# A change to a kernel

A Trainium2 kernel in Tile for eight cores. Each change is traced through the code before it is run; then its result is given, and at the end why.

## The inputs

From the reference program:

~~~python
kernel_name = 'mk_seq_preln_d2_jaxref_r8_ad51bc'
~~~

The reference program's inputs, by name, type and shape, before any split over the cores:

~~~text
L0_attn_x: bfloat16 [2, 1024, 128]
L0_attn_ln_gamma: bfloat16 [128]
L0_attn_ln_beta: bfloat16 [128]
L0_attn_w_qkv: bfloat16 [128, 3072]
L0_attn_w_out: bfloat16 [1024, 128]
L0_ffn_switch_w: bfloat16 [128, 8]
L0_ffn_switch_b: bfloat16 [8]
L0_ffn_w1: bfloat16 [8, 128, 512]
L0_ffn_b1: bfloat16 [8, 512]
L0_ffn_w2: bfloat16 [8, 512, 128]
L0_ffn_b2: bfloat16 [8, 128]
L1_attn_Wq: bfloat16 [128, 128]
L1_attn_bq: bfloat16 [128]
L1_attn_Wk: bfloat16 [128, 128]
L1_attn_bk: bfloat16 [128]
L1_attn_Wv: bfloat16 [128, 128]
L1_attn_bv: bfloat16 [128]
L1_attn_Wo: bfloat16 [128, 128]
L1_attn_bo: bfloat16 [128]
L1_ffn_W_r: bfloat16 [128, 128]
L1_ffn_W_k: bfloat16 [128, 128]
L1_ffn_W_v: bfloat16 [128, 128]
L1_ffn_mu_r: bfloat16 [128]
L1_ffn_mu_k: bfloat16 [128]
~~~

## The kernel

This version passes the check below.

~~~python
import numpy as np
import ml_dtypes
from concourse import mybir, bass
from concourse.libnrt import get_dma_mask_from_physical, logical_to_physical_core_id
ACT = mybir.ActivationFunctionType
ALU = mybir.AluOpType
BF = mybir.dt.bfloat16
F32 = mybir.dt.float32
AX = mybir.AxisListType
POOL = mybir.EngineType.Pool
GROUPS = [list(range(8))]
HALVES = [[0, 1, 2, 3], [4, 5, 6, 7]]
EPS = 1e-5
def input_shard_spec():
    return {"L0_attn_x": ("core_a", None, None)}
def _bf(a):
    return np.ascontiguousarray(a, dtype=np.float32).astype(ml_dtypes.bfloat16)
def _rope_tables():
    inv = 1.0 / 10000.0 ** (np.arange(0, 64, 2, dtype=np.float32) / 64.0)
    pos = np.maximum(np.arange(1024, dtype=np.float32) - 1.0, 0.0)
    ang = inv[:, None] * pos[None, :]
    c, s = np.cos(ang), np.sin(ang)
    cos = np.concatenate([c, c, c, c], 0)
    sin = np.concatenate([-s, s, -s, s], 0)
    return _bf(np.stack([cos, sin], 1))
def _core_consts():
    t = np.zeros((4, 128, 260), np.float32)
    for j in range(4):
        for s in range(4):
            blk = (j + s) % 4
            t[j, :, 32 * s:32 * s + 32] = 1.0 if blk <= j else 0.0
            t[j, :, 128 + 32 * s:128 + 32 * s + 32] = 1.0 if blk <= j - 1 else 0.0
        t[j, :, 256] = 1.0 if j == 3 else 0.0
        t[j, :, 257] = 0.0 if j == 3 else 1.0
        t[j, :, 258] = 0.0 if j == 0 else 1.0
    return _bf(t)
def _consts():
    c = np.zeros((128, 128 + 4 + 128 + 264 + 128), np.float32)
    c[:, 0:128] = np.eye(128)
    for p in range(128):
        c[p, 128 + (p % 32) // 8] = 1.0
    for a in range(4):
        c[:, 132 + 32 * a + 8 * a:132 + 32 * a + 8 * a + 8] = 1.0
    c[:, 260:260 + 231] = 1.0
    c[:, 524:652] = 1.0
    return _bf(c)
def _masks4(src, dsts):
    legal = [get_dma_mask_from_physical(src, d) for d in dsts]
    used, out = 0, [0] * len(dsts)
    for k in sorted(range(len(dsts)), key=lambda i: bin(legal[i]).count("1")):
        free = [e for e in range(16) if (legal[k] & ~used) >> e & 1][:4]
        assert len(free) == 4
        for e in free:
            out[k] |= 1 << e
            used |= 1 << e
    return out
CHUNKS = [(0, 4), (4, 2), (6, 2)]
def kernel(tc, ins, outs):
    nc = tc.nc
    out = outs[0]
    V, S, G, T = nc.vector, nc.scalar, nc.gpsimd, nc.tensor
    x = ins["L0_attn_x"]
    NCH = len(CHUNKS)
    d_rope = nc.inline_tensor(_rope_tables(), name="c_rope")
    d_core = nc.inline_tensor(_core_consts(), name="c_core")
    d_cst = nc.inline_tensor(_consts(), name="c_cst")
    d_idf = nc.inline_tensor(np.eye(128, dtype=np.float32), name="c_idf")
    sb = tc.alloc_tile_pool(name="sb", bufs=1)
    wk = tc.alloc_tile_pool(name="wk", bufs=3)
    psS = tc.alloc_tile_pool(name="psS", bufs=2, space=bass.MemoryType.PSUM)
    psV = tc.alloc_tile_pool(name="psV", bufs=1, space=bass.MemoryType.PSUM)
    psM = tc.alloc_tile_pool(name="psM", bufs=2, space=bass.MemoryType.PSUM)
    def mk(shape, dt, name):
        return sb.tile(shape, dt, name=name)
    def misc(shape, dt=F32):
        return psM.tile(shape, dt, tag="m", name="m")
    S.preload_act_table_set("exp_and_others")
    xa = mk([128, 8, 128], BF, "xa")
    xv = x[0].rearrange("(m p) d -> p m d", p=128)
    nc.sync.dma_start(out=xa[:, 0:4, :], in_=xv[:, 0:4, :])
    nc.scalar.dma_start(out=xa[:, 4:8, :], in_=xv[:, 4:8, :])
    pid = nc.sync.partition_id()
    j = pid % 4
    W = mk([128, 3, 256], BF, "W")
    nc.sync.dma_start(
        out=W[:],
        in_=ins["L0_attn_w_qkv"].rearrange("d (s h c) -> h d s c", s=3, h=4)[bass.ds(j, 1)].squeeze(0),
    )
    cst = mk([128, 652], BF, "cst")
    nc.scalar.dma_start(out=cst[:], in_=d_cst[:, :])
    ident = cst[:, 0:128]
    amask = cst[:, 128:132]
    onesx = cst[:, 132:260]
    ones = cst[:, 524:652]
    gb = mk([128, 2], BF, "gb")
    nc.sync.dma_start(out=gb[:, 0:1], in_=ins["L0_attn_ln_gamma"].rearrange("(d o) -> d o", o=1))
    nc.sync.dma_start(out=gb[:, 1:2], in_=ins["L0_attn_ln_beta"].rearrange("(d o) -> d o", o=1))
    rope = mk([128, 2, 1024], BF, "rope")
    nc.scalar.dma_start(out=rope[:, :, 0:512], in_=d_rope[:, :, 0:512])
    nc.sync.dma_start(out=rope[:, :, 512:1024], in_=d_rope[:, :, 512:1024])
    xov = x[0].rearrange("(m j r) d -> j m r d", m=8, j=4)
    xo = []
    for c, (m0, nm) in enumerate(CHUNKS):
        t = mk([32 * nm, 128], BF, f"xo{c}")
        nc.sync.dma_start(out=t[:], in_=xov[bass.ds(j, 1), m0:m0 + nm].squeeze(0))
        xo.append(t)
    ccst = mk([128, 260], BF, "ccst")
    nc.sync.dma_start(out=ccst[:], in_=d_core[bass.ds(j, 1)].squeeze(0))
    idf = mk([128, 128], F32, "idf")
    nc.sync.dma_start(out=idf[:], in_=d_idf[:, :])
    WO = mk([128, 8, 128], BF, "WO")
    nc.sync.dma_start(out=WO[:], in_=ins["L0_attn_w_out"].rearrange("(k p) d -> p k d", p=128))
    sw = mk([128, 8], BF, "sw")
    nc.sync.dma_start(out=sw[:], in_=ins["L0_ffn_switch_w"][:, :])
    rows = mk([1, 8 + 128], BF, "rows")
    nc.sync.dma_start(out=rows[:, 0:8], in_=ins["L0_ffn_switch_b"].rearrange("(o d) -> o d", o=1))
    nc.sync.dma_start(out=rows[:, 8:136], in_=ins["L1_attn_bo"].rearrange("(o d) -> o d", o=1))
    W1 = mk([128, 8, 512], BF, "W1")
    nc.sync.dma_start(out=W1[:], in_=ins["L0_ffn_w1"].rearrange("e c f -> c e f"))
    B1 = mk([8, 512], BF, "B1")
    nc.sync.dma_start(out=B1[:], in_=ins["L0_ffn_b1"][:, :])
    B2 = mk([8, 128], BF, "B2")
    nc.sync.dma_start(out=B2[:], in_=ins["L0_ffn_b2"][:, :])
    W2 = mk([128, 8, 4, 128], BF, "W2")
    nc.sync.dma_start(
        out=W2[:].rearrange("p e k d -> p (e k) d"),
        in_=ins["L0_ffn_w2"].rearrange("e (k p) d -> p (e k) d", p=128),
    )
    wn = ["L1_attn_Wq", "L1_attn_Wk", "L1_attn_Wv", "L1_attn_Wo", "L1_ffn_W_r", "L1_ffn_W_k", "L1_ffn_W_v"]
    Wraw = mk([128, 7, 128], BF, "Wraw")
    for i, n in enumerate(wn):
        nc.sync.dma_start(out=Wraw[:, i, :], in_=ins[n][:, :])
    cols = mk([128, 5], BF, "cols")
    for i, n in enumerate(["L1_attn_bq", "L1_attn_bk", "L1_attn_bv", "L1_ffn_mu_r", "L1_ffn_mu_k"]):
        nc.sync.dma_start(out=cols[:, i:i + 1], in_=ins[n].rearrange("(d o) -> d o", o=1))
    mhalf = mk([128, 8], F32, "mhalf")
    G.memset(mhalf[:], -0.5)
    VT = mk([128, 8, 4, 65], BF, "VT")
    G.memset(VT[:, :, :, 64:65], 1.0)
    VX = mk([128, 8, 4, 128], BF, "VX")
    V.memset(VX[:], 0.0)
    Wsw = mk([128, 2, 4, 2, 32], BF, "Wsw")
    Wv5 = W[:, 0:2, :].rearrange("p s (h u c) -> p s h u c", h=4, u=2)
    for s in range(2):
        for u in range(2):
            G.tensor_copy(Wsw[:, s, :, u, :], Wv5[:, s, :, 1 - u, :])
    gbf = mk([128, 2], F32, "gbf")
    G.tensor_copy(gbf[:], gb[:])
    xnT = mk([128, 1024], BF, "xnT")
    st = mk([128, 8, 6], F32, "st")
    mv = mk([128, 8, 2], F32, "mv")
    rs = mk([128, 8], F32, "rs")
    vv = mk([128, 8], F32, "vv")
    def ln0(h):
        for m in range(4 * h, 4 * h + 4):
            V.bn_stats(st[:, m, :], xa[:, m, :])
        for m in range(4 * h, 4 * h + 4):
            V.bn_aggr(mv[:, m, :], st[:, m, :])
        V.tensor_scalar(vv[:, 4 * h:4 * h + 4], mv[:, 4 * h:4 * h + 4, 1], 1.0 + EPS, EPS * EPS, ALU.mult, ALU.add)
        G.tensor_tensor(rs[:, 4 * h:4 * h + 4], vv[:, 4 * h:4 * h + 4], mhalf[:, 0:4], ALU.pow)
        pt = misc([128, 4, 128], BF)
        for i in range(4):
            m = 4 * h + i
            xz = wk.tile([128, 128], BF, name="xz")
            e = V if i % 2 == 0 else G
            e.tensor_scalar(xz[:], xa[:, m, :], mv[:, m, 0:1], rs[:, m:m + 1], ALU.subtract, ALU.mult)
            T.transpose(pt[:, i, :], xz[:], ident)
        pf = pt[:].rearrange("p a b -> p (a b)")
        o = 512 * h
        V.tensor_scalar(xnT[:, o:o + 256], pf[:, 0:256], gbf[:, 0:1], gbf[:, 1:2], ALU.mult, ALU.add)
        S.activation(xnT[:, o + 256:o + 512], pf[:, 256:512], ACT.Identity, bias=gbf[:, 1:2], scale=gbf[:, 0:1])
    QT = [mk([128, 1024], BF, f"QT{p}") for p in range(2)]
    KT = [mk([128, 1024], BF, f"KT{p}") for p in range(2)]
    def qk_proj(s, p, h, dst, early=False):
        o = slice(512 * h, 512 * h + 512)
        wa = W[:, s, 128 * p:128 * p + 128]
        wb = Wsw[:, s, 2 * p:2 * p + 2, :, :].rearrange("p h u c -> p (h u c)")
        t1 = wk.tile([128, 2, 512], BF, name="t1")
        if early:
            a = psS.tile([128, 2, 512], F32, name="s")
            T.matmul(a[:, 0, :], wa, xnT[:, o], start=True, stop=True)
            T.matmul(a[:, 1, :], wb, xnT[:, o], start=True, stop=True)
            t0 = wk.tile([128, 2, 512], BF, name="t0")
            for i in range(2):
                S.copy(t0[:, i, :], a[:, i, :])
                V.tensor_mul(t1[:, i, :], t0[:, i, :], rope[:, i, o])
            V.tensor_add(dst[:, o], t1[:, 0, :], t1[:, 1, :])
        else:
            for i, w in enumerate((wa, wb)):
                a = misc([128, 512])
                T.matmul(a[:], w, xnT[:, o], start=True, stop=True)
                V.tensor_mul(t1[:, i, :], a[:], rope[:, i, o])
            G.tensor_add(dst[:, o], t1[:, 0, :], t1[:, 1, :])
    def v_proj(t2_, act=False):
        a = misc([128, 2, 256])
        for i in range(2):
            t = 2 * t2_ + i
            T.matmul(a[:, i, :], xnT[:, 128 * t:128 * t + 128], W[:, 2, :], start=True, stop=True)
        o = VT[:, 2 * t2_:2 * t2_ + 2, :, 0:64]
        i_ = a[:].rearrange("p t (h c) -> p t h c", h=4)
        if act:
            S.copy(o, i_)
        else:
            V.tensor_copy(o, i_)
    ln0(0)
    qk_proj(0, 0, 0, QT[0], early=True)
    qk_proj(1, 0, 0, KT[0], early=True)
    v_proj(0, act=True)
    ln0(1)
    v_proj(1)
    def rest_proj():
        qk_proj(1, 0, 1, KT[0])
        yield
        v_proj(2)
        yield
        v_proj(3)
        yield
        qk_proj(0, 1, 0, QT[1])
        yield
        qk_proj(1, 1, 0, KT[1])
        yield
        qk_proj(1, 1, 1, KT[1])
        yield
        qk_proj(0, 0, 1, QT[0])
        yield
        qk_proj(0, 1, 1, QT[1])
        yield
    WT = mk([128, 7, 128], BF, "WT")
    colf = mk([128, 5], F32, "colf")
    swf = mk([128, 8], F32, "swf")
    onef = mk([1, 128], F32, "onef")
    rowf = mk([1, 136], F32, "rowf")
    iota = mk([128, 8], F32, "iota")
    amf = mk([128, 4], F32, "amf")
    ccf = mk([128, 3], F32, "ccf")
    def consts():
        G.tensor_copy(ccf[:], ccst[:, 256:259])
        G.tensor_copy(amf[:], amask)
        G.tensor_copy(swf[:], sw[:])
        G.memset(onef[:], 1.0)
        G.tensor_copy(rowf[:], rows[:])
        for e in range(8):
            G.memset(iota[:, e:e + 1], float(e))
        yield
        for g0, g1 in ((0, 4), (4, 7)):
            pw = misc([128, 4, 128], BF)
            for i in range(g0, g1):
                T.transpose(pw[:, i - g0, :], Wraw[:, i, :], ident)
            V.tensor_copy(WT[:, g0:g1, :], pw[:, 0:g1 - g0, :])
            yield
        G.tensor_copy(colf[:], cols[:])
        yield
    def group_send(srcs, dst, dst_of):
        with tc.collective(replica_groups=GROUPS, shared_outs=[dst], sems=1, alternate_barrier_sems=True) as cc:
            (r,) = cc.sems
            for arm in tc.SwitchCoreId([POOL], n=128):
                me = arm.logical % 8
                base = arm.logical - me
                g0 = me - me % 4
                phys = [logical_to_physical_core_id(base + g0 + k, node_id_4=arm.node_id_4) for k in range(4)]
                masks = _masks4(arm.pa.phys, phys)
                cc.remote_dma_fused([
                    bass.RemoteDMATransfer(
                        srcs=[bass.Src(srcs(k))],
                        dsts=[bass.Dst(dst_of(me % 4, k), rid=arm.pa.rid, pnc=phys[k] % 8, write_sem=r.sem)],
                        dma_engine_mask=masks[k],
                    )
                    for k in range(4)
                ])
            cc.wait_inc(r, 16, acquire=[dst])
    def layer_norm(xt, n, o):
        s6 = wk.tile([128, 6], F32, name="s6")
        m2 = wk.tile([128, 2], F32, name="m2")
        r1 = wk.tile([128, 1], F32, name="r1")
        ve = wk.tile([128, 1], F32, name="ve")
        V.bn_stats(s6[0:n, :], xt)
        V.bn_aggr(m2[0:n, :], s6[0:n, :])
        V.tensor_scalar(ve[0:n, :], m2[0:n, 1:2], EPS, None, ALU.add)
        G.tensor_tensor(r1[0:n, :], ve[0:n, :], mhalf[0:n, 0:1], ALU.pow)
        V.tensor_scalar(o, xt, m2[0:n, 0:1], r1[0:n, 0:1], ALU.subtract, ALU.mult)
    RC = [[mk([128, 128 * nm], BF, f"R{c}{p}") for p in range(2)] for c, (m0, nm) in enumerate(CHUNKS)]
    def attn_block(c, p):
        m0, nm = CHUNKS[c]
        nq = 128 * nm
        per = 4 // nm
        pv = [psV.tile([128, 4, 65], F32, name=f"pv{a}") for a in range(2)]
        def scores(u):
            s = psS.tile([128, 2, 512], F32, name="s")
            for i in range(per):
                t = per * u + i
                for a in range(2):
                    T.matmul(
                        s[:, a, nq * i:nq * i + nq], KT[p][64 * a:64 * a + 64, 128 * t:128 * t + 128],
                        QT[p][64 * a:64 * a + 64, 128 * m0:128 * m0 + nq],
                        start=True, stop=True, tile_position=(64 * a, 0), skip_group_check=True,
                    )
            pt = wk.tile([128, 2, per, nq], BF, name="pt")
            S.activation(pt[:].rearrange("p a i q -> p a (i q)"), s[:, :, 0:per * nq], ACT.Exp, scale=0.125)
            return pt
        def values(u, pt):
            for i in range(per):
                t = per * u + i
                for a in range(2):
                    for m in range(nm):
                        T.matmul(
                            pv[a][:, m, :], pt[:, a, i, 128 * m:128 * m + 128], VT[:, t, 2 * p + a, :],
                            start=(t == 0 and m == 0), stop=(t == 7), skip_group_check=True,
                        )
        nu = 8 // per
        prev = scores(0)
        for u in range(nu):
            nxt = scores(u + 1) if u + 1 < nu else None
            yield
            values(u, prev)
            prev = nxt
            yield
        cx = wk.tile([128, 4, 2, 64], BF, name="cx")
        for a in range(2):
            rc = wk.tile([128, 4], F32, name="rc")
            V.reciprocal(rc[:, 0:nm], pv[a][:, 0:nm, 64])
            V.tensor_mul(
                cx[:, 0:nm, a, :], pv[a][:, 0:nm, 0:64], rc[:, 0:nm].unsqueeze(2).to_broadcast([128, nm, 64])
            )
        cf = cx[:].rearrange("p m a c -> p (m a c)")
        R = RC[c][p]
        group_send(lambda k: cf[32 * k:32 * k + 32, 0:128 * nm], R[:], lambda me, k: R[32 * me:32 * me + 32, :])
        yield
    x2 = [mk([32 * nm, 128], F32, f"x2{c}") for c, (m0, nm) in enumerate(CHUNKS)]
    pay = [mk([128, 34 * nm], BF, f"pay{c}") for c, (m0, nm) in enumerate(CHUNKS)]
    HT = [mk([128, 4, 34 * nm], BF, f"HT{c}") for c, (m0, nm) in enumerate(CHUNKS)]
    halo_src = mk([128, 2, 9], BF, "halo_src")
    V.memset(halo_src[:, :, 0:1], 0.0)
    def tail(c, idle):
        m0, nm = CHUNKS[c]
        n = 32 * nm
        def evac(o, i, alt):
            if idle and alt:
                S.copy(o, i)
            else:
                V.tensor_copy(o, i)
        po = misc([128, 128])
        k = 0
        for p in range(2):
            pt = misc([128, 4, 128], BF)
            for m in range(nm):
                T.transpose(pt[:, m, :], RC[c][p][:, 128 * m:128 * m + 128], ident)
            ct = wk.tile([128, 4, 4, 32], BF, name="ct")
            V.tensor_copy(
                ct[:, :, 0:nm, :].rearrange("p h m r -> p m h r"),
                pt[:, 0:nm, :].rearrange("p m (h r) -> p m h r", h=4),
            )
            for hg in range(4):
                T.matmul(
                    po[0:n, :], ct[:, hg, 0:nm, :].rearrange("p m r -> p (m r)"), WO[:, 2 * hg + p, :],
                    start=(k == 0), stop=(k == 7), skip_group_check=True,
                )
                k += 1
            yield
        x1 = wk.tile([128, 128], F32, name="x1")[0:n, :]
        V.tensor_add(x1, po[0:n, :], xo[c][:])
        tt = wk.tile([128, 128], F32, name="tt")[0:n, :]
        layer_norm(x1, n, tt)
        tb = wk.tile([128, 128], BF, name="tb")[0:n, :]
        G.tensor_copy(tb, tt)
        yield
        ptf = misc([128, 128])
        T.transpose(ptf[:, 0:n], tt, idf[0:n, 0:n])
        tTf = wk.tile([128, 128], F32, name="tTf")
        V.tensor_copy(tTf[:, 0:n], ptf[:, 0:n])
        pl = misc([128, 8])
        T.matmul(pl[0:n, :], tTf[:, 0:n], swf[:], start=True, stop=False)
        T.matmul(pl[0:n, :], onef[:, 0:n], rowf[:, 0:8], start=False, stop=True)
        lg = wk.tile([128, 8], F32, name="lg")[0:n, :]
        V.tensor_copy(lg, pl[0:n, :])
        mx = wk.tile([128, 8], F32, name="mx")[0:n, :]
        ix = wk.tile([128, 8], mybir.dt.uint32, name="ix")[0:n, :]
        V.max_with_indices(mx, ix, lg)
        ixf = wk.tile([128, 1], F32, name="ixf")[0:n, :]
        V.tensor_copy(ixf, ix[:, 0:1])
        mask = wk.tile([128, 8], BF, name="mask")[0:n, :]
        V.tensor_scalar(mask, iota[0:n, :], ixf, None, ALU.is_equal)
        yield
        dm = wk.tile([128, 8, 128], BF, name="dm")
        te = wk.tile([128, 8, 128], BF, name="te")
        for h in range(2):
            e0 = slice(4 * h, 4 * h + 4)
            V.tensor_mul(
                dm[0:n, e0, 0:n], ident[0:n, 0:n].unsqueeze(1).to_broadcast([n, 4, n]),
                mask[:, e0].unsqueeze(2).to_broadcast([n, 4, n]),
            )
            pe = misc([128, 4, 128])
            T.matmul(pe[:, :, 0:n], tb, dm[0:n, e0, 0:n], start=True, stop=True)
            evac(te[:, e0, 0:n], pe[:, :, 0:n], h == 0)
        nm_ = wk.tile([128, 1], F32, name="nm")[0:n, :]
        G.tensor_scalar(nm_, mx[:, 0:1], -1.0, None, ALU.mult)
        ex = wk.tile([128, 8], F32, name="ex")[0:n, :]
        den = wk.tile([128, 1], F32, name="den")[0:n, :]
        S.activation(ex, lg, ACT.Exp, bias=nm_, accum_out=den)
        gate = wk.tile([128, 1], F32, name="gate")[0:n, :]
        V.reciprocal(gate, den)
        gm = wk.tile([128, 8], F32, name="gm")[0:n, :]
        G.tensor_scalar(gm, mask, gate, 0.5, ALU.mult, ALU.mult)
        pm = misc([8, 128], BF)
        T.transpose(pm[:, 0:n], mask, ident[0:n, 0:n])
        mT = wk.tile([8, 128], BF, name="mT")[:, 0:n]
        V.tensor_copy(mT, pm[:, 0:n])
        yield
        pb = misc([128, 128])
        T.matmul(pb[0:n, :], mT, B2[:], start=True, stop=True)
        xc = x2[c][:]
        V.scalar_tensor_tensor(xc, pb[0:n, :], gate, x1, ALU.mult, ALU.add)
        gl = wk.tile([128, 4, 128], BF, name="gl")
        for h in range(2):
            ph = misc([128, 2, 128])
            for f2 in range(2):
                f = 2 * h + f2
                for e in range(8):
                    T.matmul(
                        ph[:, f2, 0:n], W1[:, e, 128 * f:128 * f + 128], te[:, e, 0:n], start=(e == 0), stop=False
                    )
                T.matmul(ph[:, f2, 0:n], B1[:, 128 * f:128 * f + 128], mT, start=False, stop=True)
                if f2 == 0:
                    yield
            xh = wk.tile([128, 2, 128], BF, name="xh")[:, :, 0:n]
            evac(xh, ph[:, :, 0:n], True)
            sq = wk.tile([128, 2, 128], BF, name="sq")[:, :, 0:n]
            V.tensor_mul(sq, xh, xh)
            V.tensor_scalar(sq, sq, 0.044715, 1.0, ALU.mult, ALU.add)
            V.tensor_mul(sq, sq, xh)
            th = wk.tile([128, 2, 128], BF, name="th")[:, :, 0:n]
            S.activation(th, sq, ACT.Tanh, scale=0.7978845608028654)
            V.scalar_tensor_tensor(gl[:, 2 * h:2 * h + 2, 0:n], th, 1.0, xh, ALU.add, ALU.mult)
            yield
        for h in range(2):
            py = misc([128, 4, 128])
            for f in range(4):
                T.matmul(
                    py[0:n].rearrange("p e d -> p (e d)"), gl[:, f, 0:n], W2[:, 4 * h:4 * h + 4, f, :],
                    start=(f == 0), stop=(f == 3),
                )
            for e in range(4):
                V.scalar_tensor_tensor(xc, py[0:n, e, :], gm[:, 4 * h + e:4 * h + e + 1], xc, ALU.mult, ALU.add)
            yield
        x2b = wk.tile([128, 128], BF, name="x2b")[0:n, :]
        G.tensor_copy(x2b, xc)
        h2 = wk.tile([128, 128], BF, name="h2")[0:n, :]
        layer_norm(xc, n, h2)
        pt = misc([128, 2, 128], BF)
        T.transpose(pt[:, 1, 0:n], x2b, ident[0:n, 0:n])
        T.transpose(pt[:, 0, 0:n], h2, ident[0:n, 0:n])
        pc = pay[c]
        hl = halo_src[:, :, m0 + 1:m0 + nm + 1]
        V.tensor_copy(hl, pt[:, :, 0:n].rearrange("p u (m r) -> p u m r", r=32)[:, :, :, 31])
        hs = wk.tile([128, 2, 4], F32, name="hs")[:, :, 0:nm]
        V.tensor_scalar(hs, halo_src[:, :, m0:m0 + nm], ccf[:, 0:1], None, ALU.mult)
        V.scalar_tensor_tensor(
            pc[:, n:n + 2 * nm].rearrange("p (u m) -> p u m", u=2), hl, ccf[:, 1:2], hs, ALU.mult, ALU.add
        )
        evac(pc[:, 0:n], pt[:, 0, 0:n], True)
        yield
        H = HT[c]
        group_send(lambda k: pc[:], H[:], lambda me, k: H[:, (me - k) % 4, :])
        yield
    Q4 = [mk([128, 4, 33 * nm], BF, f"Q4{c}") for c, (m0, nm) in enumerate(CHUNKS)]
    K1 = mk([128, 8, 128], BF, "K1")
    KA = mk([128, 8, 128], BF, "KA")
    KB = mk([128, 8, 128], BF, "KB")
    VM = mk([128, 8, 128], BF, "VM")
    VXv = VX[:].rearrange("p t a (g b d) -> p t a g b d", g=4, b=4)
    def prep(c, idle):
        m0, nm = CHUNKS[c]
        n = 32 * nm
        H = HT[c]
        ms = slice(m0, m0 + nm)
        pk = misc([128, 4, 128])
        T.matmul(pk[:, :, 0:n], WT[:, 1, :], H[:, :, 0:n], start=True, stop=True)
        ko = K1[:, ms, :].rearrange("p m (s r) -> p s m r", s=4)
        ki = pk[:, :, 0:n].rearrange("p s (m r) -> p s m r", r=32)
        if idle:
            S.activation(ko[:, 0:2], ki[:, 0:2], ACT.Identity, bias=colf[:, 1:2])
            V.tensor_scalar(ko[:, 2:4], ki[:, 2:4], colf[:, 1:2], None, ALU.add)
        else:
            V.tensor_scalar(ko, ki, colf[:, 1:2], None, ALU.add)
        yield
        pq = misc([128, 4, 33])
        T.matmul(pq[:, 0:nm, 1:33], WT[:, 0, :], H[:, 0, 0:n], start=True, stop=True, skip_group_check=True)
        T.matmul(pq[:, 0:nm, 0], WT[:, 0, :], H[:, 3, n:n + nm], start=True, stop=True, skip_group_check=True)
        for a in range(4):
            V.tensor_scalar(
                Q4[c][:, a, :], pq[:, 0:nm, :].rearrange("p m r -> p (m r)"), colf[:, 0:1], amf[:, a:a + 1],
                ALU.add, ALU.mult,
            )
        yield
        V.tensor_mul(KA[:, ms, :], K1[:, ms, :], ccst[:, 0:128].unsqueeze(1).to_broadcast([128, nm, 128]))
        (V if idle else G).tensor_mul(
            KB[:, ms, :], K1[:, ms, :], ccst[:, 128:256].unsqueeze(1).to_broadcast([128, nm, 128])
        )
        yield
        pvv = misc([128, 4, 128])
        for m in range(nm):
            for s in range(4):
                T.matmul(
                    pvv[32 * s:32 * s + 32, m, :], H[:, s, 32 * m:32 * m + 32], WT[:, 2, :],
                    start=True, stop=True, tile_position=(0, 32 * s), skip_group_check=True,
                )
        if idle:
            S.copy(VM[:, ms, :], pvv[:, 0:nm, :])
        else:
            V.tensor_copy(VM[:, ms, :], pvv[:, 0:nm, :])
        Vv = VM[:, ms, :].rearrange("p t (g a d) -> p t g a d", g=4, a=4)
        for a in range(4):
            (V if idle or a % 2 else G).tensor_copy(VXv[:, ms, a, :, a, :], Vv[:, :, :, a, :])
        yield
    nd = []
    started = set()
    def pv_mm(o, bank, quads, lhs, rhs, tp):
        st_ = any((bank, q) not in started for q in quads)
        started.update((bank, q) for q in quads)
        T.matmul(o, lhs, rhs, start=st_, stop=False, tile_position=tp, skip_group_check=True)
    def window(c):
        if not nd:
            nd.extend(psV.tile([128, 264], F32, name=f"pv{a}") for a in range(2))
        num, dnm = nd
        m0, nm = CHUNKS[c]
        items = [(t, m) for t in range(m0 + nm) for m in range(max(t, m0), m0 + nm)]
        chunks = [items[i:i + 3] for i in range(0, len(items), 3)]
        def runs_of(ch):
            runs, i = [], 0
            while i < len(ch):
                k = i
                while k + 1 < len(ch) and ch[k + 1][0] == ch[i][0]:
                    k += 1
                runs.append((ch[i][0], ch[i][1], k - i + 1, i))
                i = k + 1
            return runs
        def scores(ch, gp):
            s = psS.tile([128, 2, 512], F32, name="s")
            sv = s[:, :, 0:396].rearrange("p g (a c) -> p g a c", a=4)
            for t, m, k, off in runs_of(ch):
                parts = [(K1, 33 * (m - m0), 33 * off, 33 * k)]
                if m == t:
                    q0 = 33 * (m - m0)
                    parts = [(KA, q0 + 1, 33 * off + 1, 32), (KB, q0, 33 * off, 1)]
                    if k > 1:
                        parts.append((K1, q0 + 33, 33 * off + 33, 33 * (k - 1)))
                for lhs, q0, o0, w in parts:
                    for gi in range(2):
                        g = 2 * gp + gi
                        T.matmul(
                            sv[:, gi, :, o0:o0 + w], lhs[32 * g:32 * g + 32, t, :],
                            Q4[c][32 * g:32 * g + 32, :, q0:q0 + w],
                            start=True, stop=True, tile_position=(32 * g, 0), skip_group_check=True,
                        )
            w = 33 * len(ch)
            pt = wk.tile([128, 2, 4, 99], BF, name="pt1")
            S.activation(pt[:, :, :, 0:w], sv[:, :, :, 0:w], ACT.Exp, scale=float(8.0 ** -0.5))
            return pt
        def values(ch, gp, pt):
            for t, m, k, off in runs_of(ch):
                for a in range(4):
                    r = pt[:, :, a, 33 * off:33 * (off + k)]
                    for gi in range(2):
                        g = 2 * gp + gi
                        pv_mm(
                            num[32 * g:32 * g + 32, 33 * m:33 * (m + k)], 0, [g],
                            VX[:, t, a, 32 * g:32 * g + 32], r[:, gi, :], (0, 32 * g),
                        )
                    for gi in range(2):
                        g = (2 * gp + gi + 2) % 4
                        pv_mm(
                            dnm[32 * g:32 * g + 32, 33 * m:33 * (m + k)], 1, [g],
                            onesx[:, 32 * a:32 * a + 32], r[:, gi, :], (0, 32 * g),
                        )
        work = [(ch, gp) for ch in chunks for gp in range(2)]
        prev = scores(*work[0])
        for i, (ch, gp) in enumerate(work):
            nxt = scores(*work[i + 1]) if i + 1 < len(work) else None
            yield
            values(ch, gp, prev)
            prev = nxt
            yield
    def masked(c):
        num, dnm = nd
        m0, nm = CHUNKS[c]
        for t in range(m0 + 1, 8):
            hi = min(t, m0 + nm)
            o = slice(33 * m0, 33 * hi)
            rhs = cst[:, 260:260 + 33 * (hi - m0)]
            pv_mm(num[:, o], 0, range(4), VM[:, t, :], rhs, None)
            pv_mm(dnm[:, o], 1, range(4), ones, rhs, None)
        yield
    bob = rows[:, 8:136]
    qd = [nc.sync, nc.scalar]
    def finish(c):
        num, dnm = nd
        m0, nm = CHUNKS[c]
        n, w = 32 * nm, 33 * nm
        o = slice(33 * m0, 33 * m0 + w)
        rd = wk.tile([128, 132], F32, name="rd")[:, 0:w]
        V.reciprocal(rd[0:64], dnm[64:128, o])
        V.reciprocal(rd[64:128], dnm[0:64, o])
        V.tensor_mul(rd, num[:, o], rd)
        rv = rd.rearrange("p (m r) -> p m r", r=33)
        c8 = wk.tile([128, 4], BF, name="c8")[:, 0:nm]
        V.tensor_scalar(c8, rv[:, :, 0], colf[:, 2:3], None, ALU.add)
        cT = wk.tile([128, 128], BF, name="cT")[:, 0:n]
        V.tensor_scalar(cT.rearrange("p (m r) -> p m r", r=32), rv[:, :, 1:33], colf[:, 2:3], None, ALU.add)
        h3T = wk.tile([128, 4, 33], BF, name="h3T")[:, 0:nm, :]
        yield
        p8 = misc([4, 128])[0:nm, :]
        T.matmul(p8, c8, WT[:, 3, :], start=True, stop=False)
        T.matmul(p8, HT[c][:, 3, n + nm:n + 2 * nm], ident, start=False, stop=False)
        T.matmul(p8, ones[0:1, 0:nm], bob, start=False, stop=True)
        px = misc([128, 128])[0:n, :]
        T.matmul(px, cT, WT[:, 3, :], start=True, stop=False)
        T.matmul(px, ones[0:1, 0:n], bob, start=False, stop=True)
        x8 = wk.tile([4, 128], F32, name="x8")[0:nm, :]
        V.tensor_copy(x8, p8)
        x3 = wk.tile([128, 128], F32, name="x3")[0:n, :]
        V.tensor_add(x3, px, x2[c][:])
        h3 = wk.tile([128, 128], BF, name="h3")[0:n, :]
        layer_norm(x3, n, h3)
        h8 = wk.tile([4, 128], BF, name="h8")[0:nm, :]
        layer_norm(x8, nm, h8)
        yield
        pt = misc([128, 128], BF)[:, 0:n]
        T.transpose(pt, h3, ident[0:n, 0:n])
        V.tensor_copy(h3T[:, :, 1:33], pt.rearrange("p (m r) -> p m r", r=32))
        p8t = misc([128, 4], BF)[:, 0:nm]
        T.transpose(p8t, h8, ident[0:nm, 0:nm])
        if m0 == 0:
            V.tensor_scalar(h3T[:, 0:1, 0], p8t[:, 0:1], ccf[:, 2:3], None, ALU.mult)
            V.tensor_copy(h3T[:, 1:nm, 0], p8t[:, 1:nm])
        else:
            V.tensor_copy(h3T[:, :, 0], p8t)
        dx = wk.tile([128, 4, 32], BF, name="dx")[:, 0:nm, :]
        V.tensor_sub(dx, h3T[:, :, 1:33], h3T[:, :, 0:32])
        xr = wk.tile([128, 128], BF, name="xr")[:, 0:n]
        xk = wk.tile([128, 128], BF, name="xk")[:, 0:n]
        for dst, i in ((xk, 4), (xr, 3)):
            V.scalar_tensor_tensor(
                dst.rearrange("p (m r) -> p m r", r=32), dx, colf[:, i:i + 1], h3T[:, :, 0:32], ALU.mult, ALU.add
            )
        yield
        pk = misc([128, 128])[:, 0:n]
        T.matmul(pk, WT[:, 5, :], xk, start=True, stop=True)
        pr = misc([128, 128])[0:n, :]
        T.matmul(pr, xr, WT[:, 4, :], start=True, stop=True)
        rl = wk.tile([128, 128], F32, name="rl")[:, 0:n]
        V.tensor_scalar(rl, pk, 0.0, None, ALU.max)
        ka = wk.tile([128, 128], BF, name="ka")[:, 0:n]
        V.tensor_mul(ka, rl, rl)
        sg = wk.tile([128, 128], F32, name="sg")[0:n, :]
        S.activation(sg, pr, ACT.Tanh, scale=0.5)
        G.tensor_scalar(sg, sg, 0.5, 0.5, ALU.mult, ALU.add)
        yield
        pw = misc([128, 128])[0:n, :]
        T.matmul(pw, ka, WT[:, 6, :], start=True, stop=True)
        V.tensor_mul(sg, sg, pw)
        fin = mk([n, 128], BF, f"fin{c}")
        V.tensor_add(fin[:], sg, x3)
        yield
        allo = mk([n, 8, 128], BF, f"allo{c}")
        with tc.collective(replica_groups=GROUPS, shared_outs=[allo[:]], sems=1) as cc:
            (r,) = cc.sems
            inc = cc.remote_dma_broadcast_einops(allo[:], fin[:], remote_sem=r, repeat="R p f -> S p R f")
            cc.wait_inc(r, inc, acquire=[allo[:]])
        av = allo[:].rearrange("p (b j) d -> p b j d", b=2)
        ov = out.rearrange("b (m j r) d -> b m r j d", m=8, j=4)
        i = 0
        for m in range(nm):
            for b in range(2):
                qd[i % 2].dma_start(out=ov[b, m0 + m], in_=av[32 * m:32 * m + 32, b])
                i += 1
        yield
    def chain(*gs):
        for g in gs:
            yield from g
    def run(g):
        for _ in g:
            pass
    def weave(main, side, ratio=1):
        side_on = True
        for _ in main:
            for _ in range(ratio):
                if side_on and next(side, 1) == 1:
                    side_on = False
        return side
    def both(*gs):
        gs = list(gs)
        while gs:
            for g in list(gs):
                if next(g, 1) == 1:
                    gs.remove(g)
                else:
                    yield
    side = chain(rest_proj(), consts())
    weave(chain(attn_block(0, 0), attn_block(0, 1)), side)
    run(side)
    side = chain(tail(0, False), prep(0, False))
    a = attn_block(1, 0)
    for _ in range(4):
        next(a)
    weave(chain(a, attn_block(1, 1)), side)
    side = chain(side, tail(1, True), prep(1, True))
    weave(chain(attn_block(2, 0), attn_block(2, 1)), side)
    t2 = chain(tail(2, True), prep(2, True))
    weave(window(0), both(side, t2))
    run(side)
    weave(window(1), t2)
    run(t2)
    side = chain(masked(0), finish(0), masked(1), finish(1), masked(2))
    weave(window(2), side)
    run(side)
    run(finish(2))
    for pool in (psM, psV, psS, wk, sb):
        pool.release()
~~~

## The check

Each version is built for the chip and then run in the instruction-level simulator with its race detector on. The run must end, and the outputs must be finite and agree with the reference within bounds. A version can fail by a data race, a semaphore race, a deadlock, NaN or inf, wrong values, a read of memory that it has not written, or a refusal by the build. The simulator fills memory that was never written with NaN and refuses most reads of bytes that still belong to an earlier tile. Tile gives a tile its slot at its first write; tiles of one tag take their slots in the order in which the code first writes them, while other ready work may be reordered; a deadlock over slots is found when the kernel is built. The race detector takes semaphore waits and drains, with what follows from them, as order. Queue order serves between TensorE's matmuls and transposes, except in the row-tile case below; on another engine it does not order a compute instruction's write after an earlier compute instruction's read, whatever the distance. It also counts as data races, when nothing orders them, two engines on one PSUM bank and 32-partition quadrant, reads included; two matmuls from different row tiles of one tiling mode into one bank and quadrant; and two Pool instructions in which different Q7 cores both read or both write the same 16 partitions, the cores being counted from each operand's start partition. A wait on an engine's compute instruction covers its earlier compute instructions. Most reads of SBUF or PSUM bytes last written under another tensor's name are refused, padding included.

## Change 1, to the kernel above

~~~diff
--- before.py
+++ after.py
@@ -74,10 +74,14 @@
         return sb.tile(shape, dt, name=name)
     def misc(shape, dt=F32):
         return psM.tile(shape, dt, tag="m", name="m")
-    S.preload_act_table_set("exp_and_others")
+    sched = tc.manual_schedule(
+        engines={mybir.EngineType.PE, mybir.EngineType.Activation, mybir.EngineType.DVE}
+    )
+    sched.__enter__()
     xa = mk([128, 8, 128], BF, "xa")
     xv = x[0].rearrange("(m p) d -> p m d", p=128)
-    nc.sync.dma_start(out=xa[:, 0:4, :], in_=xv[:, 0:4, :])
+    nc.sync.dma_start(out=xa[:, 0:2, :], in_=xv[:, 0:2, :])
+    nc.scalar.dma_start(out=xa[:, 2:4, :], in_=xv[:, 2:4, :])
     nc.scalar.dma_start(out=xa[:, 4:8, :], in_=xv[:, 4:8, :])
     pid = nc.sync.partition_id()
     j = pid % 4
@@ -133,6 +137,7 @@
     cols = mk([128, 5], BF, "cols")
     for i, n in enumerate(["L1_attn_bq", "L1_attn_bk", "L1_attn_bv", "L1_ffn_mu_r", "L1_ffn_mu_k"]):
         nc.sync.dma_start(out=cols[:, i:i + 1], in_=ins[n].rearrange("(d o) -> d o", o=1))
+    S.preload_act_table_set("exp_and_others")
     mhalf = mk([128, 8], F32, "mhalf")
     G.memset(mhalf[:], -0.5)
     VT = mk([128, 8, 4, 65], BF, "VT")
@@ -145,52 +150,67 @@
         for u in range(2):
             G.tensor_copy(Wsw[:, s, :, u, :], Wv5[:, s, :, 1 - u, :])
     gbf = mk([128, 2], F32, "gbf")
-    G.tensor_copy(gbf[:], gb[:])
+    S.copy(gbf[:], gb[:])
     xnT = mk([128, 1024], BF, "xnT")
     st = mk([128, 8, 6], F32, "st")
     mv = mk([128, 8, 2], F32, "mv")
     rs = mk([128, 8], F32, "rs")
     vv = mk([128, 8], F32, "vv")
-    def ln0(h):
+    nb = mk([128, 8], F32, "nb")
+    def ln0_stats(h):
+        hs = slice(4 * h, 4 * h + 4)
         for m in range(4 * h, 4 * h + 4):
             V.bn_stats(st[:, m, :], xa[:, m, :])
         for m in range(4 * h, 4 * h + 4):
             V.bn_aggr(mv[:, m, :], st[:, m, :])
-        V.tensor_scalar(vv[:, 4 * h:4 * h + 4], mv[:, 4 * h:4 * h + 4, 1], 1.0 + EPS, EPS * EPS, ALU.mult, ALU.add)
-        G.tensor_tensor(rs[:, 4 * h:4 * h + 4], vv[:, 4 * h:4 * h + 4], mhalf[:, 0:4], ALU.pow)
-        pt = misc([128, 4, 128], BF)
+        V.tensor_scalar(vv[:, hs], mv[:, hs, 1], 1.0 + EPS, EPS * EPS, ALU.mult, ALU.add)
+        G.tensor_tensor(rs[:, hs], vv[:, hs], mhalf[:, 0:4], ALU.pow)
+    xzs = {}
+    def ln0_scale(h):
+        hs = slice(4 * h, 4 * h + 4)
+        V.scalar_tensor_tensor(nb[:, hs], mv[:, hs, 0], -1.0, rs[:, hs], ALU.mult, ALU.mult)
         for i in range(4):
             m = 4 * h + i
-            xz = wk.tile([128, 128], BF, name="xz")
-            e = V if i % 2 == 0 else G
-            e.tensor_scalar(xz[:], xa[:, m, :], mv[:, m, 0:1], rs[:, m:m + 1], ALU.subtract, ALU.mult)
-            T.transpose(pt[:, i, :], xz[:], ident)
+            xz = xzs[m] = mk([128, 128], BF, f"xz{m}")
+            if i < 2:
+                V.tensor_scalar(xz[:], xa[:, m, :], mv[:, m, 0:1], rs[:, m:m + 1], ALU.subtract, ALU.mult)
+            else:
+                S.activation(xz[:], xa[:, m, :], ACT.Identity, bias=nb[:, m:m + 1], scale=rs[:, m:m + 1])
+    def ln0_out(h):
+        pt = misc([128, 4, 128], BF)
+        for i in (0, 2, 1, 3):
+            T.transpose(pt[:, i, :], xzs[4 * h + i][:], ident)
         pf = pt[:].rearrange("p a b -> p (a b)")
         o = 512 * h
         V.tensor_scalar(xnT[:, o:o + 256], pf[:, 0:256], gbf[:, 0:1], gbf[:, 1:2], ALU.mult, ALU.add)
         S.activation(xnT[:, o + 256:o + 512], pf[:, 256:512], ACT.Identity, bias=gbf[:, 1:2], scale=gbf[:, 0:1])
     QT = [mk([128, 1024], BF, f"QT{p}") for p in range(2)]
     KT = [mk([128, 1024], BF, f"KT{p}") for p in range(2)]
-    def qk_proj(s, p, h, dst, early=False):
+    def qk_proj(s, p, h, dst, early=True):
         o = slice(512 * h, 512 * h + 512)
         wa = W[:, s, 128 * p:128 * p + 128]
         wb = Wsw[:, s, 2 * p:2 * p + 2, :, :].rearrange("p h u c -> p (h u c)")
         t1 = wk.tile([128, 2, 512], BF, name="t1")
-        if early:
-            a = psS.tile([128, 2, 512], F32, name="s")
-            T.matmul(a[:, 0, :], wa, xnT[:, o], start=True, stop=True)
-            T.matmul(a[:, 1, :], wb, xnT[:, o], start=True, stop=True)
-            t0 = wk.tile([128, 2, 512], BF, name="t0")
-            for i in range(2):
-                S.copy(t0[:, i, :], a[:, i, :])
-                V.tensor_mul(t1[:, i, :], t0[:, i, :], rope[:, i, o])
-            V.tensor_add(dst[:, o], t1[:, 0, :], t1[:, 1, :])
-        else:
-            for i, w in enumerate((wa, wb)):
-                a = misc([128, 512])
-                T.matmul(a[:], w, xnT[:, o], start=True, stop=True)
-                V.tensor_mul(t1[:, i, :], a[:], rope[:, i, o])
-            G.tensor_add(dst[:, o], t1[:, 0, :], t1[:, 1, :])
+        a = psS.tile([128, 2, 512], F32, name="s")
+        T.matmul(a[:, 0, :], wa, xnT[:, o], start=True, stop=True)
+        T.matmul(a[:, 1, :], wb, xnT[:, o], start=True, stop=True)
+        t0 = wk.tile([128, 2, 512], BF, name="t0")
+        for i in range(2):
+            S.copy(t0[:, i, :], a[:, i, :])
+            V.tensor_mul(t1[:, i, :], t0[:, i, :], rope[:, i, o])
+        V.tensor_add(dst[:, o], t1[:, 0, :], t1[:, 1, :])
+    def qk_late(s, p, h, dst):
+        o = slice(512 * h, 512 * h + 512)
+        wa = W[:, s, 128 * p:128 * p + 128]
+        wb = Wsw[:, s, 2 * p:2 * p + 2, :, :].rearrange("p h u c -> p (h u c)")
+        t1 = wk.tile([128, 2, 512], BF, name="t1")
+        for i, w in enumerate((wa, wb)):
+            a = misc([128, 512])
+            T.matmul(a[:], w, xnT[:, o], start=True, stop=True)
+            V.tensor_mul(t1[:, i, :], a[:], rope[:, i, o])
+            if i == 1:
+                (V if (s, p, h) == (1, 0, 1) else G).tensor_add(dst[:, o], t1[:, 0, :], t1[:, 1, :])
+            yield
     def v_proj(t2_, act=False):
         a = misc([128, 2, 256])
         for i in range(2):
@@ -202,29 +222,30 @@
             S.copy(o, i_)
         else:
             V.tensor_copy(o, i_)
-    ln0(0)
+    ln0_stats(0)
+    ln0_stats(1)
+    ln0_scale(0)
+    ln0_out(0)
     qk_proj(0, 0, 0, QT[0], early=True)
     qk_proj(1, 0, 0, KT[0], early=True)
     v_proj(0, act=True)
-    ln0(1)
-    v_proj(1)
     def rest_proj():
-        qk_proj(1, 0, 1, KT[0])
+        ln0_scale(1)
+        yield
+        ln0_out(1)
+        yield
+        yield from qk_late(1, 0, 1, KT[0])
+        v_proj(1)
         yield
         v_proj(2)
         yield
         v_proj(3)
         yield
-        qk_proj(0, 1, 0, QT[1])
-        yield
-        qk_proj(1, 1, 0, KT[1])
-        yield
-        qk_proj(1, 1, 1, KT[1])
-        yield
-        qk_proj(0, 0, 1, QT[0])
-        yield
-        qk_proj(0, 1, 1, QT[1])
-        yield
+        yield from qk_late(0, 1, 0, QT[1])
+        yield from qk_late(1, 1, 0, KT[1])
+        yield from qk_late(1, 1, 1, KT[1])
+        yield from qk_late(0, 0, 1, QT[0])
+        yield from qk_late(0, 1, 1, QT[1])
     WT = mk([128, 7, 128], BF, "WT")
     colf = mk([128, 5], F32, "colf")
     swf = mk([128, 8], F32, "swf")
@@ -234,11 +255,11 @@
     amf = mk([128, 4], F32, "amf")
     ccf = mk([128, 3], F32, "ccf")
     def consts():
-        G.tensor_copy(ccf[:], ccst[:, 256:259])
-        G.tensor_copy(amf[:], amask)
-        G.tensor_copy(swf[:], sw[:])
+        V.tensor_copy(ccf[:], ccst[:, 256:259])
+        V.tensor_copy(amf[:], amask)
+        V.tensor_copy(swf[:], sw[:])
         G.memset(onef[:], 1.0)
-        G.tensor_copy(rowf[:], rows[:])
+        V.tensor_copy(rowf[:], rows[:])
         for e in range(8):
             G.memset(iota[:, e:e + 1], float(e))
         yield
@@ -248,7 +269,7 @@
                 T.transpose(pw[:, i - g0, :], Wraw[:, i, :], ident)
             V.tensor_copy(WT[:, g0:g1, :], pw[:, 0:g1 - g0, :])
             yield
-        G.tensor_copy(colf[:], cols[:])
+        V.tensor_copy(colf[:], cols[:])
         yield
     def group_send(srcs, dst, dst_of):
         with tc.collective(replica_groups=GROUPS, shared_outs=[dst], sems=1, alternate_barrier_sems=True) as cc:
@@ -278,6 +299,20 @@
         V.tensor_scalar(ve[0:n, :], m2[0:n, 1:2], EPS, None, ALU.add)
         G.tensor_tensor(r1[0:n, :], ve[0:n, :], mhalf[0:n, 0:1], ALU.pow)
         V.tensor_scalar(o, xt, m2[0:n, 0:1], r1[0:n, 0:1], ALU.subtract, ALU.mult)
+    def ln_steps(xt, n, o, extra=None):
+        s6 = wk.tile([128, 6], F32, name="s6")
+        m2 = wk.tile([128, 2], F32, name="m2")
+        r1 = wk.tile([128, 1], F32, name="r1")
+        ve = wk.tile([128, 1], F32, name="ve")
+        V.bn_stats(s6[0:n, :], xt)
+        V.bn_aggr(m2[0:n, :], s6[0:n, :])
+        V.tensor_scalar(ve[0:n, :], m2[0:n, 1:2], EPS, None, ALU.add)
+        G.tensor_tensor(r1[0:n, :], ve[0:n, :], mhalf[0:n, 0:1], ALU.pow)
+        if extra:
+            extra()
+        yield
+        V.tensor_scalar(o, xt, m2[0:n, 0:1], r1[0:n, 0:1], ALU.subtract, ALU.mult)
+        yield
     RC = [[mk([128, 128 * nm], BF, f"R{c}{p}") for p in range(2)] for c, (m0, nm) in enumerate(CHUNKS)]
     def attn_block(c, p):
         m0, nm = CHUNKS[c]
@@ -338,8 +373,7 @@
                 S.copy(o, i)
             else:
                 V.tensor_copy(o, i)
-        po = misc([128, 128])
-        k = 0
+        cts = []
         for p in range(2):
             pt = misc([128, 4, 128], BF)
             for m in range(nm):
@@ -349,24 +383,27 @@
                 ct[:, :, 0:nm, :].rearrange("p h m r -> p m h r"),
                 pt[:, 0:nm, :].rearrange("p m (h r) -> p m h r", h=4),
             )
+            cts.append(ct)
+            yield
+        po = misc([128, 128])
+        for p in range(2):
             for hg in range(4):
                 T.matmul(
-                    po[0:n, :], ct[:, hg, 0:nm, :].rearrange("p m r -> p (m r)"), WO[:, 2 * hg + p, :],
-                    start=(k == 0), stop=(k == 7), skip_group_check=True,
+                    po[0:n, :], cts[p][:, hg, 0:nm, :].rearrange("p m r -> p (m r)"), WO[:, 2 * hg + p, :],
+                    start=(hg + p == 0), stop=(hg + p == 4), skip_group_check=True,
                 )
-                k += 1
-            yield
         x1 = wk.tile([128, 128], F32, name="x1")[0:n, :]
         V.tensor_add(x1, po[0:n, :], xo[c][:])
+        yield
         tt = wk.tile([128, 128], F32, name="tt")[0:n, :]
-        layer_norm(x1, n, tt)
+        yield from ln_steps(x1, n, tt)
         tb = wk.tile([128, 128], BF, name="tb")[0:n, :]
-        G.tensor_copy(tb, tt)
-        yield
+        V.tensor_copy(tb, tt)
         ptf = misc([128, 128])
         T.transpose(ptf[:, 0:n], tt, idf[0:n, 0:n])
         tTf = wk.tile([128, 128], F32, name="tTf")
         V.tensor_copy(tTf[:, 0:n], ptf[:, 0:n])
+        yield
         pl = misc([128, 8])
         T.matmul(pl[0:n, :], tTf[:, 0:n], swf[:], start=True, stop=False)
         T.matmul(pl[0:n, :], onef[:, 0:n], rowf[:, 0:8], start=False, stop=True)
@@ -388,28 +425,30 @@
                 dm[0:n, e0, 0:n], ident[0:n, 0:n].unsqueeze(1).to_broadcast([n, 4, n]),
                 mask[:, e0].unsqueeze(2).to_broadcast([n, 4, n]),
             )
+        nm_ = wk.tile([128, 1], F32, name="nm")[0:n, :]
+        V.tensor_scalar(nm_, mx[:, 0:1], -1.0, None, ALU.mult)
+        yield
+        pes = []
+        for h in range(2):
+            e0 = slice(4 * h, 4 * h + 4)
             pe = misc([128, 4, 128])
             T.matmul(pe[:, :, 0:n], tb, dm[0:n, e0, 0:n], start=True, stop=True)
             evac(te[:, e0, 0:n], pe[:, :, 0:n], h == 0)
-        nm_ = wk.tile([128, 1], F32, name="nm")[0:n, :]
-        G.tensor_scalar(nm_, mx[:, 0:1], -1.0, None, ALU.mult)
+            yield
         ex = wk.tile([128, 8], F32, name="ex")[0:n, :]
         den = wk.tile([128, 1], F32, name="den")[0:n, :]
         S.activation(ex, lg, ACT.Exp, bias=nm_, accum_out=den)
-        gate = wk.tile([128, 1], F32, name="gate")[0:n, :]
-        V.reciprocal(gate, den)
-        gm = wk.tile([128, 8], F32, name="gm")[0:n, :]
-        G.tensor_scalar(gm, mask, gate, 0.5, ALU.mult, ALU.mult)
         pm = misc([8, 128], BF)
         T.transpose(pm[:, 0:n], mask, ident[0:n, 0:n])
         mT = wk.tile([8, 128], BF, name="mT")[:, 0:n]
         V.tensor_copy(mT, pm[:, 0:n])
-        yield
-        pb = misc([128, 128])
-        T.matmul(pb[0:n, :], mT, B2[:], start=True, stop=True)
-        xc = x2[c][:]
-        V.scalar_tensor_tensor(xc, pb[0:n, :], gate, x1, ALU.mult, ALU.add)
+        gate = wk.tile([128, 1], F32, name="gate")[0:n, :]
+        V.reciprocal(gate, den)
+        gm = wk.tile([128, 8], F32, name="gm")[0:n, :]
+        V.tensor_scalar(gm, mask, gate, 0.5, ALU.mult, ALU.mult)
+        yield
         gl = wk.tile([128, 4, 128], BF, name="gl")
+        xhs, ths = [], []
         for h in range(2):
             ph = misc([128, 2, 128])
             for f2 in range(2):
@@ -427,10 +466,18 @@
             V.tensor_mul(sq, xh, xh)
             V.tensor_scalar(sq, sq, 0.044715, 1.0, ALU.mult, ALU.add)
             V.tensor_mul(sq, sq, xh)
+            yield
             th = wk.tile([128, 2, 128], BF, name="th")[:, :, 0:n]
             S.activation(th, sq, ACT.Tanh, scale=0.7978845608028654)
-            V.scalar_tensor_tensor(gl[:, 2 * h:2 * h + 2, 0:n], th, 1.0, xh, ALU.add, ALU.mult)
-            yield
+            xhs.append(xh)
+            ths.append(th)
+        pb = misc([128, 128])
+        T.matmul(pb[0:n, :], mT, B2[:], start=True, stop=True)
+        xc = x2[c][:]
+        V.scalar_tensor_tensor(xc, pb[0:n, :], gate, x1, ALU.mult, ALU.add)
+        for h in range(2):
+            V.scalar_tensor_tensor(gl[:, 2 * h:2 * h + 2, 0:n], ths[h], 1.0, xhs[h], ALU.add, ALU.mult)
+        yield
         for h in range(2):
             py = misc([128, 4, 128])
             for f in range(4):
@@ -442,13 +489,13 @@
                 V.scalar_tensor_tensor(xc, py[0:n, e, :], gm[:, 4 * h + e:4 * h + e + 1], xc, ALU.mult, ALU.add)
             yield
         x2b = wk.tile([128, 128], BF, name="x2b")[0:n, :]
-        G.tensor_copy(x2b, xc)
         h2 = wk.tile([128, 128], BF, name="h2")[0:n, :]
-        layer_norm(xc, n, h2)
+        yield from ln_steps(xc, n, h2, lambda: V.tensor_copy(x2b, xc))
         pt = misc([128, 2, 128], BF)
         T.transpose(pt[:, 1, 0:n], x2b, ident[0:n, 0:n])
         T.transpose(pt[:, 0, 0:n], h2, ident[0:n, 0:n])
         pc = pay[c]
+        evac(pc[:, 0:n], pt[:, 0, 0:n], True)
         hl = halo_src[:, :, m0 + 1:m0 + nm + 1]
         V.tensor_copy(hl, pt[:, :, 0:n].rearrange("p u (m r) -> p u m r", r=32)[:, :, :, 31])
         hs = wk.tile([128, 2, 4], F32, name="hs")[:, :, 0:nm]
@@ -456,8 +503,6 @@
         V.scalar_tensor_tensor(
             pc[:, n:n + 2 * nm].rearrange("p (u m) -> p u m", u=2), hl, ccf[:, 1:2], hs, ALU.mult, ALU.add
         )
-        evac(pc[:, 0:n], pt[:, 0, 0:n], True)
-        yield
         H = HT[c]
         group_send(lambda k: pc[:], H[:], lambda me, k: H[:, (me - k) % 4, :])
         yield
@@ -467,6 +512,7 @@
     KB = mk([128, 8, 128], BF, "KB")
     VM = mk([128, 8, 128], BF, "VM")
     VXv = VX[:].rearrange("p t a (g b d) -> p t a g b d", g=4, b=4)
+    done = set()
     def prep(c, idle):
         m0, nm = CHUNKS[c]
         n = 32 * nm
@@ -509,7 +555,8 @@
             V.tensor_copy(VM[:, ms, :], pvv[:, 0:nm, :])
         Vv = VM[:, ms, :].rearrange("p t (g a d) -> p t g a d", g=4, a=4)
         for a in range(4):
-            (V if idle or a % 2 else G).tensor_copy(VXv[:, ms, a, :, a, :], Vv[:, :, :, a, :])
+            V.tensor_copy(VXv[:, ms, a, :, a, :], Vv[:, :, :, a, :])
+        done.add(c)
         yield
     nd = []
     started = set()
@@ -652,7 +699,7 @@
         V.tensor_mul(ka, rl, rl)
         sg = wk.tile([128, 128], F32, name="sg")[0:n, :]
         S.activation(sg, pr, ACT.Tanh, scale=0.5)
-        G.tensor_scalar(sg, sg, 0.5, 0.5, ALU.mult, ALU.add)
+        V.tensor_scalar(sg, sg, 0.5, 0.5, ALU.mult, ALU.add)
         yield
         pw = misc([128, 128])[0:n, :]
         T.matmul(pw, ka, WT[:, 6, :], start=True, stop=True)
@@ -670,7 +717,7 @@
         i = 0
         for m in range(nm):
             for b in range(2):
-                qd[i % 2].dma_start(out=ov[b, m0 + m], in_=av[32 * m:32 * m + 32, b])
+                (qd[i % 2] if c == NCH - 1 else nc.sync).dma_start(out=ov[b, m0 + m], in_=av[32 * m:32 * m + 32, b])
                 i += 1
         yield
     def chain(*gs):
@@ -694,24 +741,31 @@
                     gs.remove(g)
                 else:
                     yield
+    def skip(n):
+        for _ in range(n):
+            yield
     side = chain(rest_proj(), consts())
     weave(chain(attn_block(0, 0), attn_block(0, 1)), side)
     run(side)
-    side = chain(tail(0, False), prep(0, False))
-    a = attn_block(1, 0)
-    for _ in range(4):
-        next(a)
-    weave(chain(a, attn_block(1, 1)), side)
-    side = chain(side, tail(1, True), prep(1, True))
+    side = chain(skip(6), tail(0, False))
+    weave(chain(attn_block(1, 0), attn_block(1, 1)), side)
+    side = both(chain(side, prep(0, False)), chain(skip(6), tail(1, True)))
     weave(chain(attn_block(2, 0), attn_block(2, 1)), side)
-    t2 = chain(tail(2, True), prep(2, True))
-    weave(window(0), both(side, t2))
-    run(side)
-    weave(window(1), t2)
-    run(t2)
+    def need(c, g):
+        while c not in done:
+            next(g)
+    need(0, side)
+    s1 = chain(side, prep(1, True))
+    t2 = chain(skip(4), tail(2, True), prep(2, True))
+    bb = both(s1, t2)
+    weave(window(0), bb)
+    need(1, bb)
+    weave(window(1), bb)
+    run(bb)
     side = chain(masked(0), finish(0), masked(1), finish(1), masked(2))
     weave(window(2), side)
     run(side)
     run(finish(2))
+    sched.__exit__(None, None, None)
     for pool in (psM, psV, psS, wk, sb):
         pool.release()
~~~

### Trace

1. Hunks in order.
 - `tc.manual_schedule(engines={PE, Activation, DVE})` is entered by hand and left before the pools are released. The `xa` load is split into three DMAs.
 - The table preload moves below the loads. `gbf` moves to ScalarE.
 - `ln0` becomes `ln0_stats`, `ln0_scale` and `ln0_out`; `nb` is added, and `xz` moves from `wk` to eight `sb` tiles.
 - `qk_proj` keeps its early form. `qk_late` is a generator over tag "m". `rest_proj` is reordered.
 - `consts`, `tb`, `nm_`, `gm`, `x2b`, `sg` and the VX copies move from Pool to VectorE. `ln_steps` yields midway.
 - `tail`: both `ct` tiles are held, then `po`; both `xh` and both `th` are held until after `pb`; the `pc` evacuation moves earlier.
 - Output DMAs of chunks 0 and 1 all go on sync. The `done` set, `skip`, `need` and a new weave are added.

2. Does the delayed half of layer norm leave attention reading KT or VT too early? For `attn_block(0, 0)`, per=1 and nu=8. Main step 2u+1 traces scores(u+1), with scores(0) also in step 1, and step 2u+2 traces values(u). Side steps: 1 `ln0_scale(1)`, 2 `ln0_out(1)`, 3 and 4 `qk_late(1, 0, 1)`, 5 `v_proj(1)`, 6 `v_proj(2)`, 7 `v_proj(3)`. scores(4) is the first to need `KT[0]` columns 512 and up; it is main step 7, and side step 4 wrote them. values(2) is main 6, after side 5. values(4) is main 10, after side 6; values(6) is main 14, after side 7. The order of tracing holds every time.

3. Next, `attn_block(0, 1)`. It begins at main 18, since a chunk 0 block has 16+1 yields. Side 8-9 writes `QT[1]` h0, 10-11 `KT[1]` h0, 12-13 `KT[1]` h1. All precede main 18. `QT` h1 comes at 14-17, and attention on chunks 1 and 2 starts after `run(side)`. Closed; WT and colf are likewise complete there.

4. Arithmetic and operands of the new layer norm. `V.scalar_tensor_tensor(nb[:, hs], mv[:, hs, 0], -1.0, rs[:, hs], mult, mult)` gives -mean*rs. ScalarE computes func(scale*in+bias), so Identity with `bias=nb`, `scale=rs` equals (x-mean)*rs. Both pointers are fp32 [128,1]. `ln0_stats(h)` writes `mv` and `rs` first. The transposes in order 0, 2, 1, 3 still write `pt[:, i]` from `xzs[4h+i]`.

5. `po`: `start=(hg + p == 0)` holds only for p=0, hg=0; `stop=(hg + p == 4)` only for p=1, hg=3. The eight terms use `WO[:, 2*hg+p]` as before. `gm` is still mask*gate*0.5, and `xc` still gets `pb*gate + x1` before the `py` sums.

6. With three engines in written order, a tag whose live tiles exceed its slots could be a cycle. Count the tail's yields: 1, 2 ct; 3 po; 4, 5 layer norm; 6 ptf; 7 pl; 8 dm; 9, 10 pe; 11 gate; 12 ph half; 13 xh; 14 th and second ph half; 15 xh; 16 gl; 17, 18 py; 19, 20 layer norm; 21 send. `prep` adds 22-25.

7. Offsets. The chunk 1 weave has 2*(8+1)=18 main steps: 6 skips, then tail(0) steps 1-12. The chunk 2 weave has 18 steps, and `both` advances one generator per `next`: tail(0) 13-21, and tail(1) gets 6 skips and steps 1-3. `need(0, side)` then runs prep(0) 22-25 with tail(1) 4-6 between. In `bb`, tail(1) 7-10 goes beside the 4 skips, so tail(2) step k runs beside tail(1) step k+10.

8. Do two tails need four `xh`, `th` or `ct` slots out of 3? An `xh` lives over steps 13-16, a `ct` over 1-3. tail(0) is at 19 when tail(1) starts, and tail(2) is 10 behind tail(1). Neither phase overlaps, so two slots are in use at most. `x1` lives 3-16; tail(0) and tail(1) do not overlap there, and tail(1) with tail(2) makes two. `r1`, `m2` cross one yield; one live at worst.

9. Tag "m" has 2 slots, and `ph` is the only one of these tiles held over a yield in a tail. tail(0) holds `ph` after step 12 while attention uses only `psS` and `psV`. tail(1) step 12 pairs with tail(2) step 2, which takes one `pt` and drains it. tail(2) 12 and 14 hold `ph` while prep(1) 23 and 25 each take one tile. So ph plus one, never three; `finish` holds p8 and px, but beside window(2) or alone, and windows take none. No cycle appears on "m".

10. Does a window read an unfinished `prep`? `need(0, side)` ends only once `done.add(0)` has run after the VX copies. window(0) has 10 items, 4 chunks of items, 16 yields: tail(1) reaches 14 and tail(2) 4. `need(1, bb)` drives `s1` through step 25 before window(1). `run(bb)` completes prep(2) before `masked(0)` reads `VM` up to t=7. `next` cannot exhaust `s1` first, because `done.add` precedes its last yield.

11. Halo order: tail(1) step 21 reads `halo_src` column 4, written at tail(0) step 21; tail(2) needs column 6 from tail(1). Both are traced earlier. Its `pt` bank is read by ScalarE and VectorE, but Tile serialises same-bank access by two engines.

12. Sends by `group_send`: R00, R01, R10, R11, R20, HT0 (side step 17 of the chunk 2 weave), R21 (main 18), HT1, HT2. The order is identical on all cores, and each receiver reads after its own send in the text. How the alternating barrier semaphores are allocated is not printed; nothing shown makes two increments meet one wait.

13. New neighbours: the moved copies are legal VectorE operands, and Tile supplies the same-engine waits that the Trainium skill's Vector page says a read after write needs. Space: `xz` grows from 768 to 2048 bytes, `nb` adds 32; small. `pes` is unused. The preload still precedes the first ACTIVATE, and Identity, Exp and Tanh stay in one set.

14. Weighing: no read precedes its write, and no tag overruns its slots in written order. The riskiest new access is scores(4) on `KT[0]` h1, closed by `yield from qk_late(1, 0, 1, KT[0])` at side steps 3-4. What remains is the unprinted behaviour of the manual schedule, where a deadlock would be the likeliest failure. The forecast is a pass.

Verdict before the run: it passes the check (chance of passing: 80 in 100).

### Result

The version passed the check.

## Why change 1 passed

A near version read memory that it had not written, or went out of bounds:

~~~text
concourse.bass_interp.WorkerFailure: Worker process crashed during simulation: 1 (exit code 1), 4 (exit code 1), 6 (exit code 1), 8 (exit code 1)
Worker 1 raised RuntimeError: Attempt to read data for sbuf tensor KA_279 (id: 76) accessed memory that's uninitialized
(The other workers' errors are in this exception's `raised`, and on stderr.)
~~~

From that version to this one:

~~~diff
--- before.py
+++ after.py
@@ -513,4 +513,5 @@
     VM = mk([128, 8, 128], BF, "VM")
     VXv = VX[:].rearrange("p t a (g b d) -> p t a g b d", g=4, b=4)
+    done = set()
     def prep(c, idle):
         m0, nm = CHUNKS[c]
@@ -556,4 +557,5 @@
         for a in range(4):
             V.tensor_copy(VXv[:, ms, a, :, a, :], Vv[:, :, :, a, :])
+        done.add(c)
         yield
     nd = []
@@ -750,10 +752,15 @@
     side = both(chain(side, prep(0, False)), chain(skip(6), tail(1, True)))
     weave(chain(attn_block(2, 0), attn_block(2, 1)), side)
+    def need(c, g):
+        while c not in done:
+            next(g)
+    need(0, side)
+    s1 = chain(side, prep(1, True))
     t2 = chain(skip(4), tail(2, True), prep(2, True))
-    s1 = chain(side, prep(1, True))
-    weave(window(0), both(s1, t2))
-    run(s1)
-    weave(window(1), t2)
-    run(t2)
+    bb = both(s1, t2)
+    weave(window(0), bb)
+    need(1, bb)
+    weave(window(1), bb)
+    run(bb)
     side = chain(masked(0), finish(0), masked(1), finish(1), masked(2))
     weave(window(2), side)
~~~

The weakest point is the start of `window(0)`. `weave` advances its main generator first, so that window traces `scores(*work[0])` at once. Its first item is (0, 0), where t equals m, so `parts` begins with `KA` and then takes `KB`.

Both are written in the third step of `prep(0)`. The chunk 2 weave has 18 main steps, and `both` advances one generator per `next`, so `tail(0)` goes from step 13 only to its last, 21. `prep(0)` has then not begun.

`need(0, side)` runs it until `done.add(0)`, which stands after the KA, KB and VX writes; `need(1, bb)` does the same before `window(1)`.

The near version lacks `need`: it entered `weave(window(0), both(s1, t2))` with `prep(0)` untouched. Its message, an uninitialized read of `KA_279`, bears this out. Only the `scores` of a window read `KA`, and the near version's `run(s1)` and `run(t2)` finish `prep(1)` and `prep(2)` before the windows that need them, so the unwritten read can only be in `window(0)`. The message does not say which matmul made it.

The rule comes from the check's text and the message: most reads of never-written memory are refused, a matmul's read of `KA` among them. From the code, a read traced before its write has no writer to wait for. Slots hold too: of tag "m", `ph` plus one other tile is the most at once.

The trace in hindsight. The forecast was right. Step 10 decided it, on step 7's count. Recounted: 18 weave steps give `tail(0)` 13 to 21 and `tail(1)` 6 skips plus 3; `need(0, side)` takes 7 advances, four for `prep(0)` and three for `tail(1)`. `window(0)` has 10 items and 16 yields, so `tail(1)` reaches 14 and `tail(2)` 4. The slot pairs of steps 8 and 9 also recount.

Step 14 ranked scores(4) on `KT[0]` as riskiest; the near run shows that KA was the nearer danger, which step 10 had closed.

Steps 12 and 14 left the alternating barrier semaphores and the manual schedule open as unprinted. The pass settles both for this program in the checker; on the chip, not run.

To carry over. When generators are woven by step count, count which producer steps are traced before the consumer's first read, which the main generator issues first; look for a loop such as `need` that drives the producer past its last write.
